# A change to a kernel

A Trainium2 kernel in raw Bass. Each change is traced through the code before it is run; then its result is given, and at the end why.

## The inputs

From the reference program:

~~~python
kernel_name = 'mk_flamingo_gated_d2_seqx_r8_b63ef2'
~~~

The reference program's inputs, by name, type and shape:

~~~text
x: float32 [8, 256, 256]
ctx_2048: float32 [8, 64, 256]
g_xattn: float32 [2]
g_ffn: float32 [2]
L0_xattn_Wq: float32 [256, 256]
L0_xattn_Wg: float32 [256, 256]
L0_xattn_bg: float32 [256]
L0_xattn_Wkv: float32 [512, 256]
L0_xattn_Wo: float32 [256, 256]
L0_ffn_router_w: float32 [8, 256]
L0_ffn_w_gate: float32 [8, 256, 176]
L0_ffn_w_up: float32 [8, 256, 176]
L0_ffn_w_down: float32 [8, 176, 256]
L0_ffn_sw_gate: float32 [256, 704]
L0_ffn_sw_up: float32 [256, 704]
L0_ffn_sw_down: float32 [704, 256]
L0_ffn_shared_gate_w: float32 [256]
L1_xattn_Wq: float32 [256, 256]
L1_xattn_bq: float32 [256]
L1_xattn_Wkv: float32 [256, 512]
L1_xattn_bkv: float32 [512]
L1_xattn_Wp: float32 [256, 256]
L1_xattn_bp: float32 [256]
L1_ffn_router_w: float32 [16, 256]
L1_ffn_gate_w: float32 [16, 176, 256]
L1_ffn_up_w: float32 [16, 176, 256]
L1_ffn_down_w: float32 [16, 256, 176]
L1_ffn_shared_gate_w: float32 [704, 256]
L1_ffn_shared_up_w: float32 [704, 256]
L1_ffn_shared_down_w: float32 [256, 704]
L1_ffn_se_gate_w: float32 [1, 256]
~~~

## The kernel

This version passes the check below. Parts that the changes do not touch are left out, as marked.

~~~python
import math
from contextlib import ExitStack
import concourse.bass as bass
from concourse import mybir
F32 = mybir.dt.float32
F16 = mybir.dt.float16
I16 = mybir.dt.int16
I32 = mybir.dt.int32
U32 = mybir.dt.uint32
ACT = mybir.ActivationFunctionType
ALU = mybir.AluOpType
AX = mybir.AxisListType.X
P = 128
D = 256
C = D // P
HEADS, HD = 16, 16
# ... lines 17 to 25 left out
        self.sem, self.start = sem, start
def gated_flamingo(nc, a, out):
    T = a["x"].shape[0]
    NT = T // P
    CTX = a["ctxT"].shape[1]
# ... lines 31 to 33 left out
    KT = CTX // P
    EG = a["gu0"].shape[2]
# ... lines 36 to 42 left out
    E = (a["gu0"].shape[0], a["gu1"].shape[0])
    TOPK = (2, 4)
    NG = tuple(((T * TOPK[l] + E[l] * (P - 1)) // P + 1) // 2 for l in range(2))
    NS = tuple(2 * n for n in NG)
# ... lines 47 to 49 left out
    ys = [nc.dram_tensor(f"slot_table_{l}", [NS[l] * P, D], F32, kind="Internal").ap() for l in range(2)]
    with ExitStack() as ctx:
        def sb(name, shape, dt=F32):
# ... lines 53 to 56 left out
        x_sb = sb("x_sb", [P, NT, D])
        idf = sb("idf", [P, P])
        idh = sb("idh", [P, P], F16)
        ones_h = sb("ones_h", [P, P], F16)
# ... lines 61 to 73 left out
        EXP_COLS = 16 * (2 * C * EG + 2 * 2 * D)
        region = sb("region", [P, EXP_COLS], F16)
        reg32 = region[:, :].bitcast(F32)
        half = EXP_COLS // 2
# ... lines 78 to 88 left out
        kT = [w[:, :, :, :].rearrange("p h c n -> p (h c n)").rearrange("p (g k) -> p g k", k=CTX) for w in (ctxT, wkv)]
        kT_odd = wa0[:, :, :, :].rearrange("p h c n -> p (h c n)")[:, 0:HEADS // 2 * CTX].rearrange("p (g k) -> p g k", k=CTX)
# ... lines 91 to 129 left out
        tga = sb("tga", [P, 2])
# ... lines 131 to 149 left out
        shared_used = sem("shared_used"); experts_used = sem("experts_used")
        zeroed = [sem(f"zeroed{l}") for l in range(2)]
        stats_ready = sem("stats_ready"); rstd_ready = sem("rstd_ready")
# ... lines 153 to 164 left out
        def at_least(eng, s, base, n):
            if isinstance(base, int) and base + n <= 0:
                return
            assert isinstance(base, int) or n > 0, "a wait on a register's value has to be positive"
            if isinstance(s, Count):
                s, n = s.sem, n + s.start
            if isinstance(base, int):
                if base + n > 0:
                    eng.wait_ge(s, base + n)
            else:
                eng.wait_ge(s, base + n)
# ... lines 176 to 180 left out
        w0f, w1f, ctxf = reg32[:, 0:2560], reg32[:, 2560:4608], reg32[:, 4608:5632]
# ... lines 182 to 184 left out
        rwf = [reg32[:, 5632:5632 + C * 9], reg32[:, 5664:5664 + C * 17]]
        def inside(base, s, lo, hi):
            return not isinstance(base, int) or lo <= base + s < hi
        def bc(ap, n):
            return ap.unsqueeze(len(ap.shape)).broadcast_to(list(ap.shape) + [n])
        kv_ps = sem("kv_ps"); kv_parts = sem("kv_parts"); kv_k = sem("kv_k"); kv_kh = sem("kv_kh")
        kv_kl = sem("kv_kl"); sum_ps = sem("sum_ps"); sum_f = sem("sum_f"); sum_hi = sem("sum_hi")
        nm_ready = sem("nm_ready"); rows_ready = sem("rows_ready")
# ... lines 193 to 201 left out
        def stats(*tiles):
            nc.vector.drain()
            for n, t in enumerate(tiles):
                nc.vector.bn_stats(bst[:, n, :], x_sb[:, t, :])
            nc.vector.drain()
            for n, t in enumerate(tiles):
                nc.vector.bn_aggr(mv[:, t, :], bst[:, n, :])
# ... lines 209 to 217 stand in the diff
                    last = nc.tensor.matmul(out_, lhs(i, c), rhs(j, c), start=(c == 0 and n == 0 and not begun),
                                            stop=(c == C - 1 and n == 2 and not more))
            return last
        def bias_rows(out_, rows, skip=False):
            return nc.tensor.matmul(out_, ones_h[:, :], rows, start=False, stop=True, skip_group_check=skip)
        KSH = SFULL + 1
# ... lines 224 to 227 left out
        def both(name, *first):
            s = sem(name)
            return Count(s, 0), Count(s, first[0])
# ... lines 231 to 246 left out
        r_rows = both("r_rows", TOPK[0])
# ... lines 248 to 261 left out
        e_xT = both("e_xT", NG[0])
        e_xh = both("e_xh", NG[0])
        e_xl = both("e_xl", NG[0])
        e_gu = both("e_gu", NG[0])
        e_silu = both("e_silu", NG[0])
        e_h = both("e_h", NG[0])
        e_hT = both("e_hT", NG[0])
        e_hh = both("e_hh", NG[0])
        e_hl = both("e_hl", NG[0])
        e_d = both("e_d", NG[0])
        e_y = both("e_y", NG[0])
        XR = (4, 8)
        CR = 4
        e_ld = list(zip(*(both(f"e_ld{u}", 32 * len(range(u, NG[0], XR[0])) if u < XR[0] else 0) for u in range(XR[1]))))
        e_st = list(zip(*(both(f"e_st{u}", 16 * len(range(u, NG[0], 2))) for u in range(2))))
        c_ld, pair_ld = (list(w) for w in zip(*(both(f"c_ld{r}", 16 * TOPK[0] * NT // CR) for r in range(CR))))
        pair_ld += [Count(sem(f"pair_ld{m}"), 0) for m in range(CR, 2 * CR)]
        PAIR_SEMS = len(pair_ld)
        c_used = both("c_used", NT)
        xnf_flat = xnf[:, :, :].rearrange("p t d -> p (t d)")
        wqp32 = wqp[:, :, :, :].rearrange("p h c n -> p (h c n)").bitcast(F32)
        xg = [[w[:, 2 * PK[l] * u:2 * PK[l] * (u + 1)].rearrange("p (r d) -> p r d", d=PK[l]) for w, places in
               ((xnf_flat, min(XR[l], NT * D // (2 * PK[l]))), (wqp32, 1)) for u in range(places)][:XR[l]] for l in range(2)]
        onehot_r = xnf_flat.bitcast(F16).rearrange("p (k r t) -> p k r t", k=4, t=NT)
        onehot_c = [w0_as_f32.bitcast(F16)[:, 0:TOPK[l] * NT * NS[l]].rearrange("p (k j t) -> p k j t", k=TOPK[l], t=NT)
                    for l in range(2)]
        numbers = [w.rearrange("p (r t) -> p r t", t=NT) for w in
# ... lines 289 to 295 stand in the diff
        past_ready = sem("past_ready")
        table_zeroed = sem("table_zeroed")
# ... lines 298 to 303 left out
        LIST_STEP = tuple(CHOICES + k + 4 for k in TOPK)
# ... lines 305 to 325 left out
        def counts_pe(pe, l):
# ... lines 327 to 329 left out
            for t in range(NT):
                last = nc.tensor.matmul(PS[:, 6, (t + 1) * E[l]:(NT + 1) * E[l]], ones_h[:, :],
                                        selm[:, t:t + 1, 0:E[l]].broadcast_to([P, NT - t, E[l]]),
                                        start=False, stop=(t == NT - 1), skip_group_check=True)
            last.then_inc(r_count[l].sem, 1)
        def list_pe(pe, l, k):
# ... lines 336 to 339 left out
            if k == TOPK[l] - 1:
                last.then_inc(r_list[l].sem, 1)
        def tiles_pe(pe, l):
            at_least(pe, r_past[l], 0, 1)
            nc.tensor.matmul(PS[:, 6, 288:288 + NS[l]], tile_e[:, :], idh[:, 0:NS[l]], start=True, stop=True,
                             skip_group_check=True).then_inc(r_texp[l].sem, 1)
        def route_act(act, l):
            act.wait_ge(rstd_ready, 2 + 3 * l)
            at_least(act, r_nm[l], 0, 1)
            for j in range(NT // 2 + 1):
                if j < NT // 2:
                    t = 2 * j
                    nc.scalar.activation(xnf[:, t, :], x_sb[:, t, :], ACT.Identity, bias=nmr[:, t:t + 1],
                                         scale=rstd[:, t:t + 1]).then_inc(r_xn[l].sem, 1)
                if j >= 1:
                    at_least(act, r_xT[l], 0, j)
                    nc.scalar.activation(xnT[:, 0, :, (j - 1) * TB:j * TB],
                                         PS[:, (j - 1) % 2, :].rearrange("p (c n) -> p c n", c=C), ACT.Copy).then_inc(r_xh[l].sem, 1)
        def softmax_act(act, l):
            at_least(act, r_shift[l], 0, 1)
            nc.scalar.activation(ex[:, :, 0:E[l]], ex[:, :, 0:E[l]], ACT.Exp)
            nc.scalar.activation(sm[:, 1, :], lg[:, :, E[l]], ACT.Exp, scale=-1.0).then_inc(r_exp[l].sem, 1)
        def route_dve(dve, l):
            n = E[l]
            dve.wait_ge(rstd_ready, 2 + 3 * l)
            nc.vector.scalar_tensor_tensor(nmr[:, :], mv[:, :, 0], -1.0, rstd[:, :], ALU.mult, ALU.mult)\
                .then_inc(r_nm[l].sem, 1)
            def normalise(t):
                nc.vector.tensor_scalar(xnf[:, t, :], x_sb[:, t, :], mv[:, t, 0:1], rstd[:, t:t + 1],
                                        ALU.subtract, ALU.mult).then_inc(r_xd[l].sem, 1)
# ... lines 370 to 382 left out
        def best_dve(dve, l):
            n, k_ = E[l], TOPK[l]
# ... lines 385 to 395 left out
            nc.vector.tensor_tensor(hot, bc(slotk[:, 0:k_, :], n),
                                    io[:, 0:n].unsqueeze(1).unsqueeze(1).broadcast_to([P, k_, NT, n]), ALU.is_equal)
# ... lines 398 to 402 left out
        def best_slots(dve, l):
            n, k_ = E[l], TOPK[l]
# ... lines 405 to 432 left out
        def bases_dve(dve, l):
# ... lines 434 to 454 left out
            nc.vector.tensor_scalar(tile_e[:, :], ones_h[:, :], ve[:, 0:1], float(n - 1), ALU.mult, ALU.min).then_inc(r_past[l].sem, 1)
# ... lines 456 to 523 left out
        def route_part_pe(pe, l, s):
# ... lines 525 to 529 left out
            elif CHOICES + 4 <= s < CHOICES + 4 + k_:
# ... lines 531 to 544 left out
        def zero_slots(sp, n):
            tiles = NS[1] // ZERO_PARTS
            sp.dma_start(ys[1][n * tiles * P:(n + 1) * tiles * P, :].rearrange("(n p) d -> n p d", p=P),
                         xw[1][T // 2:T // 2 + P, 0:D].unsqueeze(0).broadcast_to([tiles, P, D])).then_inc(table_zeroed, 16)
        def rows_dma(sp, l):
            for g in range(NG[l]):
                at_least(sp, e_y[l], 0, g + 1)
                sp.dma_start(ys[l][2 * g * P:(2 * g + 2) * P, :].rearrange("(n p) d -> p n d", p=P),
                             yb[g % 2].rearrange("p (n d) -> p n d", n=2)).then_inc(e_st[l][g % 2].sem, 16)
                if l == 0 and g % 3 == 1 and g // 3 < LOOP_ITEMS:
                    load_item(sp, FIRST_ITEMS + 4 + g // 3)
        def out_dma(sp):
            for t in range(NT):
                at_least(sp, c_used[1], 0, t // 2 + 1)
                at_least(sp, s_accr[1], 0, t // 4 + 1)
                sp.dma_start(out.rearrange("(t p) d -> t p d", p=P)[t], x_sb[:, t, :]).then_inc(out_done, 16)
        def ffn_pool(pl, l):
            def gather(g):
                at_least(pl, e_h[l], 0, g + 1 - XR[l])
                for n in range(2):
                    nc.gpsimd.indirect_dma_start(xg[l][g % XR[l]][:, n, :], None, xw[l][:, :],
                                                 bass.IndirectOffsetOnAxis(ap=ids[:, 2 * g + n:2 * g + n + 1], axis=0))\
                        .then_inc(e_ld[l][g % XR[l]].sem, 16)
            if l == 0:
                split_items(pl, 0, FIRST_ITEMS)
# ... lines 570 to 573 left out
            for g in range(NG[l]):
# ... lines 575 to 578 left out
        def needed_rows(pl, end):
            at_least(pl, r_place[1], 0, 1)
            pl.wait_ge(past_ready, 1)
            past = [nc.gpsimd.value_load(past_i[0:1, u, end:end + 1], min_val=0, max_val=8 * NG[1] - 16) for u in range(2)]
            for u in range(2):
                at_least(pl, e_st[1][u], past[u], 16)
                nc.gpsimd.tensor_tensor(past_seen[:, u, end:end + 1], mhalf[0:1, 0:1], mhalf[0:1, 0:1], ALU.add)
        def stored_rows(pl, l):
            at_least(pl, r_place[l], 0, 1)
# ... lines 588 to 599 stand in the diff
            for k in range(TOPK[1] - 1, -1, -1):
                needed_rows(pl, TOPK[1] - 1 - k)
                for t in range(NT):
# ... lines 603 to 605 left out
                    nc.gpsimd.indirect_dma_start(y_pair[m][:, t % 2, :], None, ys[1][:, :],
# ... lines 607 to 614 left out
        def ffn_pe(pe, l):
# ... lines 616 to 622 left out
            def shared_down(s):
# ... lines 624 to 627 left out
                first = shared_sums(l, s)
                for i in range(4):
                    for n, (h, j) in enumerate(HL if k < SFULL else HL[:2]):
                        last = nc.tensor.matmul(PS[:, first + i // 2, i % 2 * D:(i % 2 + 1) * D],
# ... lines 632 to 691 left out
            pe.drain().then_inc(experts_used, 1)
# ... lines 693 to 701 left out
        def ffn_act(act, l):
            def shared_silu(s):
# ... lines 704 to 706 left out
                nc.scalar.activation(wk1[0:r, u, :], PS[0:r, 2 * u, :], ACT.Silu, scale=1 / SW).then_inc(s_silu[l].sem, 1)
            def shared_high(s):
# ... lines 709 to 711 left out
                nc.scalar.activation(wkh[0:r, s % HR, :], wk1[0:r, 2 + u, :], ACT.Copy).then_inc(s_hh[l].sem, 1)
            for s in range(HALF + 1):
# ... lines 714 to 719 left out
                if s == 2:
                    nc.scalar.activation(numbers[l], bc(io[:, 0:P], NT), ACT.Copy).then_inc(r_numbers[l].sem, 1)
            def high_x(base, s):
                at_least(act, e_xT[l], base, s + 1)
                nc.scalar.activation(wkh[:, 2 * (s % 2), :], PS[:, 4 + s % 2, :], ACT.Copy).then_inc(e_xh[l].sem, 1)
            def group(base, s):
                u = s % 2
                if inside(base, s, 0, NG[l] - 1):
                    high_x(base, s + 1)
                if inside(base, s, 0, NG[l]):
                    at_least(act, e_gu[l], base, s + 1)
                    at_least(act, e_h[l], base, s - 1)
                    nc.scalar.activation(wk1[:, u, 0:EG].rearrange("p (n i) -> p n i", n=2), PS[:, 2 * u:2 * u + 2, 0:EI],
                                         ACT.Silu, scale=1 / SW).then_inc(e_silu[l].sem, 1)
                if inside(base, s, 1, NG[l] + 1):
                    at_least(act, e_hT[l], base, s)
                    nc.scalar.activation(wkh[:, 6 - 2 * u, 0:2 * P], PS[:, 6, 0:2 * P], ACT.Copy)
                    nc.scalar.activation(wkh[0:EREM, 6 - 2 * u, 2 * P:4 * P], PS[0:EREM, 6, 2 * P:4 * P],
                                         ACT.Copy).then_inc(e_hh[l].sem, 1)
            at_least(act, s_d[l], 0, HALF)
            high_x(0, 0)
            steps(act, NG[l] + 1, 2, 4, 2, group)
            at_least(act, e_d[l], 0, NG[l])
# ... lines 743 to 749 left out
        def ffn_dve(dve, l):
            n_ = E[l]
            def shared_out(b):
                at_least(dve, s_d[l], 0, (b + 1) * KSH)
                dve.drain()
                first = shared_sums(l, b * KSH)
                for i in range(4):
                    t = 4 * b + i
# ... lines 758 to 771 stand in the diff
                xt = x_sb[:, t:t + 2, :]
                last = nc.vector.scalar_tensor_tensor(xt, y_pair[m], tga[:, 1:2], xt, ALU.mult, ALU.add)
                if k == 0:
                    last.then_inc(c_used[1].sem, 1)
            def combine_pairs(i):
                def through(i):
                    if i < 0:
                        return 0
                    return TOPK[1] * NT // 2 if i >= LAST_PAIRS else PAIRS_LEAD + 3 * i // 2
# ... lines 781 to 817 left out
            def group(base, s):
                u = s % 2
                if inside(base, s, 0, NG[l] - 1):
                    low_x(base, s + 1)
                if inside(base, s, 0, NG[l]):
# ... lines 823 to 828 left out
                if inside(base, s, 1, NG[l] + 1):
# ... lines 830 to 834 left out
                if inside(base, s, 2, NG[l] + 2):
                    at_least(dve, e_d[l], base, s - 1)
                    at_least(dve, e_st[l][u], base * 8, 16 * ((s - 2) // 2))
# ... lines 838 to 841 left out
            steps(dve, NG[l] + 2, XR[l], XR[l], 3, group)
            for s in range(HALF, NSH + 3):
# ... lines 844 to 847 left out
                    shared_product(s)
                if l == 0:
# ... lines 850 to 865 stand in the diff
        q_frac = sem("q_frac"); q_int = sem("q_int"); q_T = sem("q_T"); q_ready = sem("q_ready")
        h_qk = sem("h_qk"); h_max = sem("h_max"); h_exp = sem("h_exp")
        h_pT = [sem(f"h_pT{u}") for u in range(4)]; h_pv = sem("h_pv")
# ... lines 869 to 874 stand in the diff
            if n >= 0:
                eng.wait_ge(h_pT[n % 4], 16 * (n // 4 + 1))
# ... lines 877 to 896 left out
        k_rows = [k_store[:, 8 * P * t:8 * P * (t + 1)] for t in range(KT)]
# ... lines 898 to 904 left out
        v_bank = PS[:, 7, :].bitcast(F16).rearrange("p (m t n) -> p m t n", m=C, t=KT)
        v_rows = [wk1[:, m, 0:CTX // 2].bitcast(F16) for m in range(C)]
        vf = [xnf[:, 8 + 2 * m:10 + 2 * m, :].rearrange("p r d -> p (r d)") for m in range(C)]
        def values_pe_transposes(pe):
            pe.wait_ge(p_vq, 1)
            for m in range(C):
                for t in range(KT):
                    last = nc.tensor.transpose(v_bank[:, m, t], v_rows[m][:, t * P:(t + 1) * P], idh[:, :])
            last.then_inc(p_vT, 1)
        def values_act_weights(act):
            act.wait_ge(p_sv, 1)
            for c in range(C):
                last = nc.scalar.activation(wqp[:, 0, c, D:2 * D], w1v[:, c, 3 * D:4 * D], ACT.Copy,
                                            scale=svw[:, c:c + 1])
            last.then_inc(p_wh, 1)
        def values_act_copies(act):
# ... lines 921 to 923 left out
            for m in range(C):
                nc.scalar.activation(Vi[:, :, m * P:(m + 1) * P], v_bank[:, m], ACT.Copy)
# ... lines 926 to 961 left out
        def keys_act_rows(act, j):
            act.wait_ge(p_k, j + 1)
            nc.scalar.activation(kf[:, 2 * j * D:2 * (j + 1) * D], PS[:, 7, :], ACT.Copy).then_inc(p_kf, 1)
# ... lines 965 to 975 left out
        def keys_pe_transposes(pe, t):
            if t == 0:
                pe.wait_ge(p_kf, 2)
            else:
                pe.wait_ge(p_kd, t)
# ... lines 981 to 985 left out
        def keys_act(act, t):
            act.wait_ge(p_kT, t + 1)
            for i in range(2):
                last = nc.scalar.activation(kT[i][:, :, t * P:(t + 1) * P],
# ... lines 990 to 1006 stand in the diff
                                           ALU.mult, ALU.mult).then_inc(nm_ready, 1)
        o_bank, q_bank = PS[:, 5, :], PS[:, 7, :]
# ... lines 1009 to 1032 left out
        def queries_act(act, G):
            at_least(act, q_xT, 0, G + 1)
            at_least(act, q_ps, 0, G)
            nc.scalar.activation(q_hl[:, 0, :], q_bank, ACT.Copy).then_inc(q_xh, 1)
        def query_copies(act, t):
            at_least(act, q_T, 0, t + 1)
            at_least(act, h_qk, 0, 2 * (t - 2) * PAIRS)
            nc.scalar.activation(q_iT[t % 3].rearrange("p g n -> p (g n)"), q_bank.bitcast(F16),
                                 ACT.Copy).then_inc(q_ready, 1)
# ... lines 1042 to 1054 left out
            nc.vector.reciprocal(small[:, 0:2, :], q_s)
        def query_fractions(dve, G):
            dve.drain()
# ... lines 1058 to 1086 stand in the diff
        ROWS, TO_PE, HIGH_Q, LOW_Q, PRODUCTS, LARGEST, SCALES, FRACTIONS, PARTS, BACK, COPIES = 0, 0, 2, 4, 4, 7, 8, 9, 11, 12, 13
        def chain_start(G):
            return max((GSTEPS - 1) * (G - 1), GSTEPS * (G - 1) - 3)
# ... lines 1090 to 1094 left out
        def attn1_pe(pe):
            def logits(s):
# ... lines 1097 to 1099 left out
                for h in range(2):
                    at_least(pe, h_exp, 0, 2 * s + h + 1 - LB)
                    keys = kT_odd[:, pair, :] if h else kT[pair // 4][:, pair % 4, :]
                    nc.tensor.matmul(PS[:, (2 * s + h) % LB, :], q_iT[t % 3][:, pair, :], keys, start=True, stop=True).then_inc(h_qk, 1)
            def weighted(s):
# ... lines 1105 to 1110 left out
                for h in range(2):
                    head = 2 * pair + h
                    for k in range(KT):
                        last = nc.tensor.matmul(w_bank[t % 2][:, head * HD:(head + 1) * HD],
                                                h_T[s % 4][:, (h * KT + k) * P:(h * KT + k + 1) * P],
                                                Vi[:, k, head * HD:(head + 1) * HD], start=(k == 0), stop=(k == KT - 1))
# ... lines 1117 to 1132 left out
            pe.wait_ge(p_kpad, 1)
# ... lines 1134 to 1136 left out
            for s in range(STEPS):
# ... lines 1138 to 1143 left out
                G = query_step(s, TO_PE)
                if G is not None:
                    queries_pe(pe, G)
                for j in range(2):
                    G = query_step(s, PRODUCTS + j)
                    if G is not None:
                        query_products(pe, G, j)
                    G = query_step(s, BACK + 2 * j)
# ... lines 1152 to 1161 left out
        def attn1_act(act):
            def exponentials(s):
                u, pair, v = s % 3, s % PAIRS, (s // PAIRS) % 2
                wait_transposed(act, s - 4)
                if s == 2:
                    at_least(act, c_used[0], 0, NT)
                for h in range(2):
                    head = 2 * pair + h
                    at_least(act, h_max, 0, 2 * s + h + 1)
                    nc.scalar.activation(h_count[s % 4][:, h * CTX:(h + 1) * CTX], PS[:, (2 * s + h) % LB, :], ACT.Exp, scale=-1.0, bias=h_nb[u][:, h:h + 1],
                                         accum_out=o_sum[v][:, head:head + 1]).then_inc(h_exp, 1)
            def output_high(o):
                at_least(act, o_T, 0, o + 1)
                at_least(act, o_y, 0, o)
                nc.scalar.activation(o_hl[:, 0, :], o_bank, ACT.Copy, scale=FRAC).then_inc(o_hi, 1)
            at_least(act, s_hl[0], 0, NSH)
            at_least(act, s_d[0], 0, NSH)
            for s in range(STEPS):
# ... lines 1180 to 1182 left out
                if s == 1:
                    query_copies(act, 1)
                G = query_step(s, HIGH_Q)
                if G is not None:
                    queries_act(act, G)
                for j in range(2):
                    G = query_step(s, COPIES + 2 * j)
                    if G is not None:
                        query_copies(act, 2 * G + j)
                o = output_step(s, 6)
# ... lines 1193 to 1199 stand in the diff
                    at_least(dve, h_qk, 0, 2 * s + h + 1)
                    nc.vector.tensor_scalar(h_any[(2 * s + h) % 6], PS[:, (2 * s + h) % LB, :], LEVELS, None, ALU.add, ALU.min,
                                            accum_out=h_nb[s % 3][:, h:h + 1]).then_inc(h_max, 1)
# ... lines 1203 to 1215 left out
            def update(o):
                at_least(dve, o_y, 0, o + 1)
                xt = x_sb[:, 2 * o:2 * o + 2, :].rearrange("p t d -> p (t d)")
                nc.vector.scalar_tensor_tensor(xt, o_bank, tgw[:, 1:2], xt, ALU.mult, ALU.add).then_inc(o_x, 1)
            for s in range(STEPS):
# ... lines 1221 to 1234 stand in the diff
                if G is not None:
                    queries_low(dve, G)
                G = query_step(s, LARGEST)
                if G is not None:
                    query_largest(dve, G)
                G = query_step(s, SCALES)
                if G is not None:
                    query_scales(dve, G)
                G = query_step(s, FRACTIONS)
# ... lines 1244 to 1252 left out
                if o is not None:
                    stats(2 * o, 2 * o + 1)
            stats_end(0, NT)
# ... lines 1256 to 1258 left out
        GU_EARLY = half // (4 * EG)
# ... lines 1260 to 1271 left out
        items.append((P, a["sdn1"][SFULL * P:, :].unsqueeze(1), sdn[:, 0, SFULL:SFULL + 1, :], sdn[:, 1, SFULL:SFULL + 1, :]))
        ROUNDS0 = 2 + E[0] // 2
        FIRST_ITEMS, LOOP_ITEMS = 4, 6
        LATER_ITEMS = FIRST_ITEMS + LOOP_ITEMS
        BEFORE_KEYS = GU_EARLY + 2
        def staged(n):
            rows, src = items[n][:2]
            _, c_, w_ = src.shape
# ... lines 1280 to 1285 left out
        def split_part(pl, n, part):
            rows, src, hi, lo = items[n]
            w = staged(n)
            if part == 0:
                if n == GU_EARLY:
                    pl.wait_ge(experts_used, 1)
# ... lines 1292 to 1312 left out
        def split_items(pl, first, end):
            for n in range(first, end):
                for part in range(3):
                    split_part(pl, n, part)
# ... lines 1317 to 1327 left out
        def _(sp):
# ... lines 1329 to 1332 left out
            sp.dma_start(x_sb[:, :, :], a["x"].rearrange("(t p) d -> p t d", p=P)).then_inc(ld_x, 16)
            sp.dma_start(g4[:, 0:2], a["g_xattn"].rearrange("(o n) -> o n", o=1).broadcast_to([P, 2])).then_inc(ld_small, 16)
            sp.dma_start(g4[:, 2:4], a["g_ffn"].rearrange("(o n) -> o n", o=1).broadcast_to([P, 2])).then_inc(ld_small, 16)
            for n, name in enumerate(("bq", "bk", "bp")):
                sp.dma_start(brow32[:, n, :], a[name].rearrange("(o n) -> o n", o=1).broadcast_to([LO_ROW + 1, D])).then_inc(ld_small, 16)
            sp.dma_start(bv[:, :], a["bvT"]).then_inc(ld_small, 16)
            sp.dma_start(bg[:, :], a["bg"].rearrange("(o n) -> o n", o=1).broadcast_to([LO_ROW + 1, D])).then_inc(ld_small, 16)
# ... lines 1340 to 1385 left out
        def split_on_pool(pl, slot, seen, cols, hi, lo, rows=P):
# ... lines 1387 to 1407 left out
        def split_experts0(pl, first, end):
            for e in range(first, end):
# ... lines 1410 to 1441 left out
        def queries(pl, G):
# ... lines 1443 to 1445 left out
            for t in (2 * G, 2 * G + 1):
                last = nc.gpsimd.tensor_scalar(q_row[:, t % 2 * D:(t % 2 + 1) * D], x_sb[:, t, :], rstd[:, t:t + 1], nmr[:, t:t + 1],
# ... lines 1448 to 1459 left out
        def query_parts(pl, t):
# ... lines 1461 to 1465 left out
                nc.gpsimd.tensor_scalar(q_i[:, u, :, i, :], q3, 1.0, 0.0, ALU.mult, ALU.add)
            pl.drain()
# ... lines 1468 to 1473 stand in the diff
            for t in range(4, 7):
                gather_rows(pl, t)
            inverse_deviation(2, 0, EARLY)
            for t in range(7, 9):
                gather_rows(pl, t)
            pl.wait_ge(nm_ready, 2)
# ... lines 1480 to 1482 left out
            for t in range(2):
                query_integers(pl, t)
# ... lines 1485 to 1495 stand in the diff
                G = query_step(s, ROWS)
# ... lines 1497 to 1502 stand in the diff
                    if G is not None:
                        query_integers(pl, 2 * G + j)
                    G = query_step(s, PARTS + 1 + 2 * j)
# ... lines 1506 to 1508 left out
        def _(pl):
# ... lines 1510 to 1512 left out
            nc.gpsimd.memset(ones_h[:, :], 1.0)
# ... lines 1514 to 1525 left out
            nc.gpsimd.affine_select(out=tri[:, :], in_=ones_h[:, :], compare_op=ALU.is_gt, fill=0.0, base=0,
# ... lines 1527 to 1557 left out
            def inverse_deviation(n, first=0, end=NT):
                pl.wait_ge(stats_ready, n + 1)
                nc.gpsimd.tensor_tensor(rstd[:, first:end], ve[:, first:end], mhalf[:, first:end],
                                        ALU.pow).then_inc(rstd_ready, 1)
            inverse_deviation(0)
            split_layer0(pl)
            inverse_deviation(1)
            split_experts0(pl, E[0] - 2, E[0])
            ffn_pool(pl, 0)
            ahead_pool(pl, inverse_deviation)
            attn1_pool(pl, inverse_deviation)
            inverse_deviation(4)
            ffn_pool(pl, 1)
            combine_rows(pl)
        @block.scalar
        def _(act):
            act.wait_ge(ld_ctx, 16)
            nc.scalar.activation(ctxT[:, 0].rearrange("p c n -> p (c n)"), ctxf, ACT.Copy).then_inc(hi_done, 1)
            act.wait_ge(ld_w0, 16)
            for cols in W0_PARTS:
                nc.scalar.activation(wa0[:, 0, :, cols], w0v[:, :, cols], ACT.Copy, scale=SW).then_inc(hi_done, 1)
            def high_w1():
                act.wait_ge(ld_w1, 16)
                nc.scalar.activation(wqp[:, 0, :, 0:D], w1v[:, :, 0:D], ACT.Copy, scale=SW)
                nc.scalar.activation(wkv[:, 0, :, :], w1v[:, :, D:3 * D], ACT.Copy, scale=SW).then_inc(hi_done, 1)
                act.wait_ge(ld_rw, 32)
                for l in range(2):
                    nc.scalar.activation(rw[l][:, 0].rearrange("p c n -> p (c n)"), rwf[l], ACT.Copy, scale=SW).then_inc(hi_done, 1)
                act.wait_ge(ld_small, 112)
                nc.scalar.activation(tg[:, :], g4[:, :], ACT.Tanh).then_inc(tg_ready, 1)
            for t in range(KT + 1):
                u = t % 2
                if t < KT:
# ... lines 1591 to 1593 left out
                    nc.scalar.activation(wk1[:, 2 * u, 0:D], PS[:, u, 0:D], ACT.Exp, scale=1 / SW)
                    nc.scalar.activation(wk1[:, 2 * u, D:2 * D], PS[:, u, 0:D], ACT.Relu, scale=1 / SW)
                    nc.scalar.activation(wkh[:, 2 * u, 0:D], PS[:, u, D:2 * D], ACT.Copy, scale=1 / SW).then_inc(kv_parts, 1)
                    act.wait_ge(kv_k, t + 1)
                    nc.scalar.activation(wkh[:, 2 * u + 1, 0:D], wk1[:, 2 * u + 1, 0:D], ACT.Copy).then_inc(kv_kh, 1)
                if t == 0:
                    high_w1()
                for b in (2 * t - 2, 2 * t - 1) if t >= 1 else ():
                    act.wait_ge(sum_f, b + 1)
                    nc.scalar.activation(KV[:, 0, b].rearrange("p m k e -> p (m k e)"), la_t[b % 2],
                                         ACT.Copy).then_inc(sum_hi, 1)
            meet(act, 1)
            act.wait_ge(nm_ready, 1)
            def normalise(base, s):
                at_least(act, a_xT, base, s - 1)
                for i in range(2):
                    if isinstance(base, int):
                        t = 2 * (base + s) + i
                        xt, r, m = x_sb[:, t, :], rstd[:, t:t + 1], nmr[:, t:t + 1]
                    else:
                        t = bass.ds(base * 2 + (2 * s + i), 1)
                        xt, r, m = x_sb[:, t, :].rearrange("p o d -> p (o d)"), rstd[:, t], nmr[:, t]
                    last = nc.scalar.activation(xnf[:, 2 * (s % 2) + i, :], xt, ACT.Identity, bias=m, scale=r)
                last.then_inc(a_xn, 1)
            def high_x(base, s):
                at_least(act, a_xT, base, s + 1)
                nc.scalar.activation(la_x[s % 2][0], PS[:, 0, :], ACT.Copy).then_inc(a_xh, 1)
            def batch(s):
# ... lines 1622 to 1625 left out
                if 3 <= s < NB + 3:
                    at_least(act, a_ogT, 0, s - 2)
                    at_least(act, a_out, 0, s - 3)
                    nc.scalar.activation(la_oh, PS[:, 5, :], ACT.Copy).then_inc(a_ogh, 1)
                if s < NB:
# ... lines 1631 to 1635 left out
                    nc.scalar.activation(la_t[s % 2], PS[:, 2, :], ACT.Tanh, scale=0.5 / SW).then_inc(a_act, 1)
                    at_least(act, a_phi, 0, s + 1)
                    at_least(act, a_nd, 0, s)
                    nc.scalar.activation(la_ph, la_phi, ACT.Copy).then_inc(a_phih, 1)
# ... lines 1640 to 1659 left out
        def _(dve):
# ... lines 1661 to 1693 left out
            def sums(t):
# ... lines 1695 to 1697 left out
                for b in pair:
                    f = la_t[b % 2].rearrange("p (k e) -> p k e", e=P)
                    nc.vector.tensor_tensor(f, PS[:, 2 + 2 * (t % 2) + b % 2, :].rearrange("p (k e) -> p k e", e=P),
                                            headmask[:, :].unsqueeze(1).broadcast_to([P, 4, P]), ALU.mult).then_inc(sum_f, 1)
# ... lines 1702 to 1707 left out
            for t in range(KT):
# ... lines 1709 to 1711 left out
                else:
                    stats(*range(4 * t, 4 * t + 4))
                    if t == KT - 1:
                        stats_end(0, NT)
                    sums(t - 1)
            sums(KT - 1)
            meet(dve, 1)
            dve.wait_ge(rstd_ready, 1)
            nc.vector.scalar_tensor_tensor(nmr[:, :], mv[:, :, 0], -1.0, rstd[:, :], ALU.mult, ALU.mult)\
                .then_inc(nm_ready, 1)
# ... lines 1722 to 1724 left out
            def batch(s):
# ... lines 1726 to 1734 left out
                if s >= 4:
                    at_least(dve, a_out, 0, s - 3)
                    t = 2 * (s - 4)
                    xt = x_sb[:, t:t + 2, :].rearrange("p t d -> p (t d)")
                    nc.vector.scalar_tensor_tensor(xt, PS[:, 6, :], tg[:, 0:1], xt, ALU.mult, ALU.add).then_inc(a_x, 1)
                    stats(t, t + 1)
# ... lines 1741 to 1767 left out
            for s in range(NB + 4):
                batch(s)
# ... lines 1770 to 1777 stand in the diff
        def _(pe):
            pe.wait_ge(lo_done, 2)
# ... lines 1780 to 1785 left out
            for t in range(KT):
# ... lines 1787 to 1789 left out
                if t + 1 < KT:
# ... lines 1791 to 1796 left out
                for b in (2 * t, 2 * t + 1):
                    r = slice(SB_ * (b % 2), SB_ * (b % 2 + 1))
                    for m in range(C):
# ... lines 1800 to 1804 left out
                        for i in range(2):
                            last = nc.tensor.matmul(bank[:, P:2 * P], km[i], ones_h[r, :], start=(i == 0), stop=(i == 1))
# ... lines 1807 to 1912 left out
def kernel(**inputs):
# ... lines 1914 to 1920 left out
    shape = inputs["x"].shape
# ... lines 1922 to 1925 left out
~~~

## The check

Each version is built for the chip and then run in the instruction-level simulator with its race detector on. The run must end, and the outputs must be finite and agree with the reference within bounds. A version can fail by a data race, a semaphore race, a deadlock, NaN or inf, wrong values, a read of memory that it has not written, or a refusal by the build. The simulator fills memory that was never written with NaN and refuses most reads of bytes that still belong to an earlier tile. The race detector takes semaphore waits and drains, with what follows from them, as order. Queue order serves between TensorE's matmuls and transposes, except in the row-tile case below; on another engine it does not order a compute instruction's write after an earlier compute instruction's read, whatever the distance. It also counts as data races, when nothing orders them, two engines on one PSUM bank and 32-partition quadrant, reads included; two matmuls from different row tiles of one tiling mode into one bank and quadrant; and two Pool instructions in which different Q7 cores both read or both write the same 16 partitions, the cores being counted from each operand's start partition. A wait on an engine's compute instruction covers its earlier compute instructions. Most reads of SBUF or PSUM bytes last written under another tensor's name are refused, padding included.

## Change 1, to the kernel above

~~~diff
--- before.py
+++ after.py
@@ -209,9 +209,10 @@
         def stats_end(first, end):
             nc.vector.drain()
             nc.vector.tensor_scalar(ve[:, first:end], mv[:, first:end, 1], LN_EPS, None, ALU.add).then_inc(stats_ready, 1)
-        EARLY = LATE = 4
+        EARLY, LATE = 2, 4
+        FIRST_PAIR = 3
         PAIRS_LEAD, LAST_PAIRS = 2, NT + 3
-        STATS_STEPS = (4, 8, 14)
+        STATS_STEPS = {5: (0, 1), 12: (2, 3), 13: (4, 5), 15: (6, 7), 16: (8, 9), 17: (10, 11)}
         def mm3(out_, lhs, rhs, more=False, begun=False):
             for c in range(C):
                 for n, (i, j) in enumerate(HL):
@@ -289,7 +290,9 @@
                    (region[:, half - 5120:half - 5120 + P * NT], ctxT[:, :, :, :].rearrange("p h c n -> p (h c n)"))]
         yb = [w0_as_f32[:, 512 * u:512 * (u + 1)] for u in range(2)]
         expert_of = [w0_as_f32[:, 1024:1024 + NS[l] * E[l]].rearrange("p (j e) -> p j e", e=E[l]) for l in range(2)]
-        yr = [xnf_flat[:, r * 2 * D:(r + 1) * 2 * D].rearrange("p (k d) -> p k d", d=D) for r in range(CR)]
+        FIRST_ROWS = EXP_COLS // 2 - 7 * 4 * D
+        yr = [reg32[:, first:first + 4 * D].rearrange("p (t k d) -> p t k d", k=TOPK[0], d=D)
+              for first in (*range(FIRST_ROWS, EXP_COLS // 2, 4 * D), half // 2)]
         GU_PLACES = E[1] * 4 * EG // 2 // D
         first_place = [*range(0, 2 * NT, 2), *range(GU_PLACES, GU_PLACES + 2 * NT - 2, 2), 2 * NT]
         y_pair = [reg32[:, n * D:(n + 2) * D].rearrange("p (t d) -> p t d", d=D) for n in first_place]
@@ -588,12 +591,13 @@
             for u in range(2):
                 at_least(pl, e_st[l][u], 0, 16 * len(range(u, NG[l], 2)))
         def gather_rows(pl, t):
-            r = t % CR
-            at_least(pl, c_used[0], 0, t + 1 - CR)
+            m = t // 2
+            if t % 2 == 0:
+                at_least(pl, c_ld[m % CR], 0, 64 * (m // CR))
             for k in range(TOPK[0]):
-                nc.gpsimd.indirect_dma_start(yr[r][:, k, :], None, ys[0][:, :],
+                nc.gpsimd.indirect_dma_start(yr[m][:, t % 2, k, :], None, ys[0][:, :],
                                              bass.IndirectOffsetOnAxis(ap=place[:, k, t:t + 1], axis=0))\
-                    .then_inc(c_ld[r].sem, 16)
+                    .then_inc(c_ld[m % CR].sem, 16)
         def pair_of(k, t):
             return (TOPK[1] - 1 - k) * NT // 2 + t // 2
         def combine_rows(pl):
@@ -758,14 +762,11 @@
                     last = nc.vector.scalar_tensor_tensor(x_sb[:, t, :], PS[:, first + i // 2, i % 2 * D:(i % 2 + 1) * D],
                                                           sgate[:, t:t + 1], x_sb[:, t, :], ALU.mult, ALU.add)
                 last.then_inc(s_accr[l].sem, 1)
-            def combine(t):
-                r = t % CR
-                at_least(dve, c_ld[r], 0, 16 * TOPK[0] * (t // CR + 1))
-                for k in range(2):
-                    dve.drain()
-                    last = nc.vector.scalar_tensor_tensor(x_sb[:, t, :], yr[r][:, k, :], tga[:, 0:1],
-                                                          x_sb[:, t, :], ALU.mult, ALU.add)
-                last.then_inc(c_used[0].sem, 1)
+            def combine(m, k):
+                at_least(dve, c_ld[m % CR], 0, 64 * (m // CR + 1))
+                xt = x_sb[:, 2 * m:2 * m + 2, :]
+                dve.drain()
+                nc.vector.scalar_tensor_tensor(xt, yr[m][:, :, k, :], tga[:, 0:1], xt, ALU.mult, ALU.add).then_inc(c_used[0].sem, 1)
             def combine_pair(m):
                 k, t = TOPK[1] - 1 - m // (NT // 2), 2 * (m % (NT // 2))
                 at_least(dve, pair_ld[m % PAIR_SEMS], 0, 32 * (m // PAIR_SEMS + 1))
@@ -850,16 +851,16 @@
                     ahead_dve(dve, i)
                 if HALF + 1 <= s < NSH + 1:
                     shared_low(s - 1)
-                if l == 0 and 1 <= i < 1 + NT - LATE:
-                    combine(i - 1)
+                if l == 0 and FIRST_PAIR <= i < FIRST_PAIR + NT:
+                    combine((i - FIRST_PAIR) // 2, (i - FIRST_PAIR) % 2)
                 if l == 1 and i <= LAST_PAIRS:
                     combine_pairs(i)
                 if l == 0 and i in STATS_STEPS:
-                    b = STATS_STEPS.index(i)
-                    stats(*range(4 * b, 4 * b + 4))
-                    if b == 0:
+                    stats(*STATS_STEPS[i])
+                    if i == min(STATS_STEPS):
                         stats_end(0, EARLY)
-            return combine
+                    if i == max(STATS_STEPS):
+                        stats_end(EARLY, NT - LATE)
         p_v = sem("p_v"); p_vq = sem("p_vq"); p_vT = sem("p_vT"); p_sv = sem("p_sv"); p_wh = sem("p_wh")
         p_k = sem("p_k"); p_kq = sem("p_kq"); p_kT = sem("p_kT"); p_kd = sem("p_kd"); p_kpad = sem("p_kpad"); p_kf = sem("p_kf"); p_ks = sem("p_ks")
         q_xn = sem("q_xn"); q_xT = sem("q_xT"); q_xh = sem("q_xh"); q_xl = sem("q_xl"); q_ps = sem("q_ps")
@@ -869,6 +870,7 @@
         o_norm = sem("o_norm"); o_T = sem("o_T"); o_hi = sem("o_hi"); o_lo = sem("o_lo"); o_y = sem("o_y"); o_x = sem("o_x")
         PAIRS = HEADS // 2
         NQ = NT * PAIRS
+        LATE_STEPS = (20, 36)
         AHEAD, BEHIND, LB = 2, 4, 5
         STEPS = NQ + 2 * PAIRS
         def wait_transposed(eng, n):
@@ -990,17 +992,26 @@
                                             PS[:, 7, i * 256:(i + 1) * 256].bitcast(F16)
                                             .rearrange("p (g n) -> p g n", n=P), ACT.Copy, scale=-1.0)
             last.then_inc(p_kd, 1)
-        def keys_apart(dve):
-            at_least(dve, p_kd, 0, KT)
-            for u in range(2):
-                at_least(dve, e_st[0][u], 0, 16 * len(range(u, NG[0], 2)))
-            nc.vector.memset(kT_odd[0:P // 2], 0.0)
-            for i in range(2):
-                nc.vector.tensor_copy(kT_odd[P // 2:P, 4 * i:4 * i + 4, :], kT[i][P // 2:P])
-            dve.drain()
-            for i in range(2):
-                last = nc.vector.memset(kT[i][P // 2:P], 0.0)
-            last.then_inc(p_kpad, 1)
+        KEY_PARTS, KEYS_AT = 12, 3
+        def keys_apart(act, n):
+            def clear(w):
+                w = w.rearrange("p g (a n) -> p (g a) n", n=P)
+                r = w.shape[0]
+                return nc.scalar.activation(w, ones_h[0:r, :].unsqueeze(1).broadcast_to([r, w.shape[1], P]), ACT.Copy, scale=0.0)
+            if n == 0:
+                at_least(act, p_kd, 0, KT)
+                for u in range(2):
+                    at_least(act, e_st[0][u], 0, 16 * len(range(u, NG[0], 2)))
+            g = 2 * (n % 4)
+            even = kT[g // 4][:, g % 4:g % 4 + 2, :]
+            if n < 4:
+                last = nc.scalar.activation(kT_odd[P // 2:P, g:g + 2, :], even[P // 2:P], ACT.Copy)
+            elif n < 8:
+                last = clear(kT_odd[0:P // 2, g:g + 2, :])
+            else:
+                last = clear(even[P // 2:P])
+            if n == KEY_PARTS - 1:
+                last.then_inc(p_kpad, 1)
         def deviations_dve(dve, n, first, end):
             dve.wait_ge(rstd_ready, n)
             nc.vector.scalar_tensor_tensor(nmr[:, first:end], mv[:, first:end, 0], -1.0, rstd[:, first:end],
@@ -1058,29 +1069,29 @@
             nc.vector.tensor_tensor(q_t.rearrange(heads2, h=HEADS, d=HD), q4, bc(small[:, 0:2, :], HD),
                                     ALU.mult).then_inc(q_frac, 1)
         def ahead_pe(pe, i):
-            if i == 8:
+            if i == 9:
                 at_least(pe, e_y[0], 0, NG[0])
                 queries_pe(pe, 0)
-            if i == 10:
+            if i == 11:
                 for j in range(2):
                     query_products(pe, 0, j)
-            if i == 13:
+            if i == 14:
                 query_transposes(pe, 0)
         def ahead_act(act, i):
+            if i == 9:
+                queries_act(act, 0)
+            if i == 14:
+                query_copies(act, 0)
+            if KEYS_AT <= i < KEYS_AT + KEY_PARTS:
+                keys_apart(act, i - KEYS_AT)
+        def ahead_dve(dve, i):
+            if i == 7:
+                deviations_dve(dve, 3, 0, EARLY)
             if i == 8:
-                queries_act(act, 0)
-            if i == 13:
-                query_copies(act, 0)
-        def ahead_dve(dve, i):
-            if i == 6:
-                deviations_dve(dve, 3, 0, EARLY)
-            if i == 5:
-                keys_apart(dve)
-            if i == 7:
                 nc.vector.memset(q_i[:, :, :, 3, :], 0.0)
-            if i == 9:
+            if i == 10:
                 queries_low(dve, 0)
-            if i == 11:
+            if i == 12:
                 query_largest(dve, 0)
                 query_scales(dve, 0)
                 query_fractions(dve, 0)
@@ -1193,7 +1204,7 @@
                 if o is not None:
                     output_high(o)
             meet(act, 3)
-        def attn1_dve(dve, combine):
+        def attn1_dve(dve):
             def maxima(s):
                 at_least(dve, h_exp, 0, 2 * (s - 3) + 2)
                 for h in range(2):
@@ -1221,14 +1232,15 @@
                 t, pair = s // PAIRS, s % PAIRS
                 if s < NQ:
                     maxima(s)
-                if s < 2:
-                    for n in range(LATE // 2):
-                        combine(NT - LATE + s * LATE // 2 + n)
                 if s == 2:
-                    stats(*range(NT - LATE, NT))
-                    stats_end(EARLY, NT)
-                if s == 5:
-                    deviations_dve(dve, 4, EARLY, NT)
+                    deviations_dve(dve, 4, EARLY, NT - LATE)
+                if s in LATE_STEPS:
+                    t = NT - LATE + 2 * LATE_STEPS.index(s)
+                    stats(t, t + 1)
+                    if t == NT - 2:
+                        stats_end(NT - LATE, NT)
+                if s == LATE_STEPS[-1] + 6:
+                    deviations_dve(dve, 5, NT - LATE, NT)
                 if pair == BEHIND + 1 and 1 <= t <= NT:
                     normalised(t - 1)
                 G = query_step(s, LOW_Q)
@@ -1468,6 +1480,7 @@
             nc.gpsimd.tensor_tensor(q_i[:, u, :, 1, :], q3, q_i[:, u, :, 0, :], ALU.subtract).then_inc(q_int, 1)
         def ahead_pool(pl, inverse_deviation):
             stored_rows(pl, 0)
+            pl.wait_ge(experts_used, 1)
             for t in range(0, 4):
                 gather_rows(pl, t)
             split_items(pl, LATER_ITEMS, LATER_ITEMS + 1)
@@ -1485,11 +1498,13 @@
                 query_parts(pl, t)
             for t in range(14, NT):
                 gather_rows(pl, t)
-            split_items(pl, LATER_ITEMS + 1, BEFORE_KEYS)
+            split_items(pl, LATER_ITEMS + 1, LATER_ITEMS + 2)
+            inverse_deviation(3, EARLY, NT - LATE)
+            split_items(pl, LATER_ITEMS + 2, BEFORE_KEYS)
         def attn1_pool(pl, inverse_deviation):
             for s in range(NQ):
-                if s == 3:
-                    inverse_deviation(3, EARLY, NT)
+                if s == LATE_STEPS[-1] + 2:
+                    inverse_deviation(4, NT - LATE, NT)
                 n, part = split_turn(s)
                 if n is not None:
                     split_part(pl, n, part)
@@ -1497,6 +1512,8 @@
                 if G is not None:
                     if 2 * G == EARLY:
                         pl.wait_ge(nm_ready, 3)
+                    if 2 * G == NT - LATE:
+                        pl.wait_ge(nm_ready, 4)
                     queries(pl, G)
                 for j in range(2):
                     G = query_step(s, PARTS + 2 * j)
@@ -1770,8 +1787,8 @@
             stats_end(0, NT)
             meet(dve, 2)
             route_dve(dve, 0)
-            combine = ffn_dve(dve, 0)
-            attn1_dve(dve, combine)
+            ffn_dve(dve, 0)
+            attn1_dve(dve)
             route_dve(dve, 1)
             ffn_dve(dve, 1)
         @block.tensor
~~~

### Trace

1. The hunks, in order.
 - Constants: `EARLY, LATE = 2, 4`, `FIRST_PAIR = 3`, and `STATS_STEPS` as a dict of step to tile pair.
 - `yr` moves from `xnf_flat` to eight places in `reg32`, each 4*D fp32 columns.
 - `gather_rows` works by pair m = t // 2 and waits on `c_ld` instead of `c_used`.
 - `combine(m, k)` handles two tiles per instruction and increments `c_used` each time.
 - The layer-0 tail of `ffn_dve` runs all combines and more stats. A `stats_end(EARLY, NT - LATE)` is added and the return is dropped.
 - `LATE_STEPS = (20, 36)` is added.
 - `keys_apart` moves from DVE to ACT in 12 parts (`kT`, `kT_odd`, `p_kpad`).
 - The `ahead_*` steps shift by one.
 - `attn1_dve` loses its combines and gains late stats and `deviations_dve(dve, 5, ...)`.
 - `ahead_pool` gains a wait on `experts_used` and `inverse_deviation(3, EARLY, NT - LATE)`.
 - `attn1_pool` gets `inverse_deviation(4, NT - LATE, NT)` at s = 38 and a wait for `nm_ready` 4.
 - The DVE block drops `combine`.

2. Sizes. The old three groups of four stats covered NT - LATE = 12 tiles, so NT = 16 and NQ = 128. `EARLY` to `NT - LATE` is tiles 2..11, and late is 12..15. The stats keys 5, 12, 13, 15, 16, 17 cover tiles 0..11 in pairs. Each pair m is combined at i = 3+2m and 4+2m: pair 0 at 3, 4 (stats 5), pair 4 at 11, 12 (stats 16), pair 5 at 13, 14 (stats 17). All combines precede their stats.

3. `c_ld` counts. Does each semaphore reach the old total of 16*TOPK*NT/CR = 128? Semaphore m % 4 gets pairs m and m+4, each 2 tiles * 2 k * 16 = 64, total 128. Pair m+4 is issued only after `at_least(pl, c_ld[m % CR], 0, 64 * (m // CR))`, so two generations cannot mix. The base of `pair_ld` stays 128. `c_used` gets 8*2 = 16 increments, equal to NT, so its layer-1 base and ACT's wait at s == 2 hold. Closed.

4. `keys_apart` on ACT. Parts 0..3 read `even[P // 2:P]` and parts 8..11 write those bytes. The old `dve.drain()` is gone, and queue order on ACT does not order a write after a read. What stands between i = 3..6 and i = 11? `shared_silu` increments `s_silu`, and `shared_high` reads the product in `wk1[0:r, 2 + u, :]`. The waits that would carry ACT's progress back to ACT are on left-out lines, so this is probable but not proved. The operands are legal for ACT: fp16 SBUF, start partitions 0 or 64, broadcast source `ones_h` written by Pool at the start. `p_kpad` rises once on part 11, and PE waits for 1.

5. `yr[7]` at `half // 2`. In fp16 columns it is [half, half + 2048). `GU_EARLY = half // (4 * EG)` and the experts_used wait at `n == GU_EARLY` suggest that item n lies at 4*EG*n. Items GU_EARLY and GU_EARLY+1 would then overlap `yr[7]`. `ahead_pool` gathers t = 14, 15, then waits only for stats_ready 4 (i = 17) before `split_items(LATER_ITEMS + 2, BEFORE_KEYS)`, while `combine(7, 1)` runs at i = 18. That looks unordered. The item destinations and the middle of `split_part` are left out, so it stays a strong suspicion.

6. `stats_ready`, which each `stats_end` raises by 1. In the new version:
 - first DVE `stats_end(0, NT)`: 1
 - the one before `meet(dve, 2)`: 2
 - i = 5: 3
 - i = 17: 4
 - attention s = 36, `if t == NT - 2: stats_end(NT - LATE, NT)`: 5
 - the final `stats_end(0, NT)` after the attention loop: 6

 In the old version the last was 5, since the calls were 1, 2, b == 0, s == 2 and the final one.

7. The Pool side. `inverse_deviation(n)` waits `stats_ready, n + 1`. The calls are n = 0, 1, 2 (0..EARLY), the new 3 (2..11), and the new 4 (12..15) at s = 38. Each matches its `stats_end`. Then the untouched block line `inverse_deviation(4)` follows `attn1_pool`. It waits for stats_ready >= 5, which was already met at s = 36. The final `stats_end(0, NT)` makes 6, and nothing in this call waits for 6.

8. Can something else order that Pool read after DVE's final write of `ve`? The Pool block goes straight from `attn1_pool(pl, inverse_deviation)` to `inverse_deviation(4)`. The printed part of the `attn1_pool` loop waits on `nm_ready` 3 and 4 and on query progress, and its query work ends before the last outputs. The final `ve` comes from the attention output updates and their stats, which follow the last queries. So `nc.gpsimd.tensor_tensor(rstd[:, 0:16], ve[:, 0:16], ...)` can read `ve` while or before DVE writes it.

9. The consumer side. `rstd_ready` rises once per call: 1, 2, 3, 4, and 5 at s = 38, then 6 in the last call. `route_dve` and `route_act` for l = 1 keep `wait_ge(rstd_ready, 2 + 3 * l)`, that is 5. Before the change the fifth increment was the final one. Now the fifth is the late attention slice, so the wait is already satisfied when `route_dve(dve, 1)` starts. It reads `rstd[:, :]` in the `nmr` product with no wait on Pool's sixth computation, which writes all of `rstd`. A meeting after attention could order engines up to that point, but no meeting stands between Pool's last `inverse_deviation(4)` and route 1. The increment of that instruction is what the route should await, and it does not.

10. `nm_ready`. The DVE increments come from the initial product (1), then `deviations_dve` 3, 4 and 5 give 2, 3 and 4. Pool waits 2 for the first queries, 3 at 2G = 2 and 4 at 2G = 12. The rstd waits 3, 4 and 5 match the first five Pool increments. Deadlock check: late stats at s = 36 feed Pool at s = 38, then DVE at s = 42. The queries of G = 6 start near 7*5 - 3 = 32 or later, depending on GSTEPS, whose line is left out. No cycle is evident from the printed lines.

11. Ranking. The surest fault is the stale numbering of the last deviation. The extra `stats_end` and extra Pool call shift both semaphores by one, but `inverse_deviation(4)` and `2 + 3 * l` keep their old values. This leaves unordered accesses to `ve` (DVE write, Pool read) and `rstd` (Pool write, DVE and ACT reads). It could also give wrong values, but the race detector should report it as a data race. The possible `yr[7]` overlap would be the same class and earlier in time. The forecast is a data race.

Verdict before the run: it fails with a data race (chance of passing: 3 in 100).

### Result

The version failed with a data race.

~~~text
RaceCondition: Single-core race (core 0)
WRITE(sb_ve) without proper synchronization with prior op READ(sb_ve) which is Pool instruction #457, but this WRITE is only synchronized with Pool instructions through #444.
Prior Instruction I-1713 :  PL TensorTensor wait:S[stats_ready]>=5 out=[dt.float32@sb_rstd_set:[[16, 128], [1, 16]]] in=[dt.float32@sb_ve_set:[[16, 128], [1, 16]], dt.float32@sb_mhalf_set:[[16, 128], [1, 16]]] op=AluOpType.pow  update:S[rstd_ready]++1
Current Instruction I-5772 : DVE TensorScalarPtr out=[dt.float32@sb_ve_set:[[16, 128], [1, 16]]] in=[dt.float32@sb_mv_set+1:[[32, 128], [2, 16]], 0.00001] op0=AluOpType.add reverse0=False op1=AluOpType.bypass reverse1=False apply_transpose=False is_tensor_scalar_addr=False is_scalar_tensor_tensor=False is_tensor_tensor_scan=False negate_second_output=False  update:S[stats_ready]++1
~~~

## Trying a fix

Steps 6 to 9 found it: Pool #457, the 16-column read of `sb_ve` waiting `stats_ready`>=5, is `inverse_deviation(4)`; DVE I-5772 is the final `stats_end(0, NT)`, raising it to 6. The repair renumbers this call and both layer-1 `rstd_ready` waits.

~~~diff
--- before.py
+++ after.py
@@ -348,5 +348,5 @@
                              skip_group_check=True).then_inc(r_texp[l].sem, 1)
         def route_act(act, l):
-            act.wait_ge(rstd_ready, 2 + 3 * l)
+            act.wait_ge(rstd_ready, 2 + 4 * l)
             at_least(act, r_nm[l], 0, 1)
             for j in range(NT // 2 + 1):
@@ -365,5 +365,5 @@
         def route_dve(dve, l):
             n = E[l]
-            dve.wait_ge(rstd_ready, 2 + 3 * l)
+            dve.wait_ge(rstd_ready, 2 + 4 * l)
             nc.vector.scalar_tensor_tensor(nmr[:, :], mv[:, :, 0], -1.0, rstd[:, :], ALU.mult, ALU.mult)\
                 .then_inc(r_nm[l].sem, 1)
@@ -1584,5 +1584,5 @@
             ahead_pool(pl, inverse_deviation)
             attn1_pool(pl, inverse_deviation)
-            inverse_deviation(4)
+            inverse_deviation(5)
             ffn_pool(pl, 1)
             combine_rows(pl)
~~~

The last Pool call now waits for the sixth `stats_end`, and both layer-1 routes wait for the sixth `rstd_ready` increment; layer 0 still waits for 2. Six increments exist on each semaphore, so no cycle or missing count appears. The message came from the end of attention, which weighs against an earlier race on `yr[7]` or `kT`. A fault in layer 1 that this one hid remains the main risk. Chance of passing: 83 in 100.

The patched version passed the check.

The run confirms that the renumbered waits suffice and that no second fault in layer 1 lay behind this one; the patched version was not run on a chip. The patch cures the fault, since the last Pool call and both layer-1 routes now wait for the final increments, and it gives up no part of the change. The two route waits were not tested without each other or without the Pool edit.

## Why change 1 failed

The deciding rule is the check's: waits and drains make order, and a write needs it after another engine's read. Before the change the final `stats_end` and the final deviation were each fifth, so waits for 5 covered them. A chip could be harmed too: the Trainium skill's architecture page says engines run in parallel and synchronize only through semaphores, so Pool could use stale variances.

The trace in hindsight. The forecast of a data race was right. Steps 6 and 7 decided it and hold; step 9's count of `rstd_ready` also holds, and the patch answers it. Its "no meeting stands between" rested partly on left-out lines.

Step 10's "start near 7*5 - 3 = 32 or later" takes 7 for `GSTEPS`, whose line is left out, and its lower end cannot be. Pool waits for `nm_ready` 4 before G = 6, and that needs its own `inverse_deviation(4, NT - LATE, NT)` at s = 38, so a start at 32 to 37 would hang. The patched version keeps these lines and ends, so G = 6 starts at s = 38 or later.

Steps 4 (`kT` write after read) and 5 (`yr[7]`) rested on left-out lines. The patched version keeps both and the detector reports neither, so both doubts are closed for the check.

To carry over. When a change adds or removes an increment of a counting semaphore, recount every later wait on it, including untouched literals such as `inverse_deviation(4)` and formulas such as `2 + 3 * l`.
